# A change to a kernel

A Trainium2 kernel in raw Bass. Each change is traced through the code before it is run; then its result is given, and at the end why.

## The inputs

From the reference program:

~~~python
kernel_name = 'mk_gnn_ffn_d1_gnn_r8_3f4dca'
~~~

The reference program's inputs, by name, type and shape:

~~~text
x: float32 [6250, 256]
src: int32 [100000]
dst: int32 [100000]
L0_gnn_W: float32 [4, 256, 64]
L0_gnn_attn: float32 [4, 128]
L0_gnn_W_out: float32 [256, 256]
L0_ffn_router_w: float32 [8, 256]
L0_ffn_w1: float32 [8, 256, 256]
L0_ffn_b1: float32 [8, 256]
L0_ffn_w2: float32 [8, 256, 256]
L0_ffn_b2: float32 [8, 256]
~~~

## The kernel

This version passes the check below. Parts that the changes do not touch are left out, as marked.

~~~python
from contextlib import ExitStack
import concourse.bass as bass
from concourse import mybir
F32 = mybir.dt.float32
F32R = mybir.dt.float32r
BF16 = mybir.dt.bfloat16
I32 = mybir.dt.int32
U32 = mybir.dt.uint32
ALU = mybir.AluOpType
ACT = mybir.ActivationFunctionType
AX = mybir.AxisListType.X
ENG = mybir.EngineType
P = 128
# ... lines 14 to 16 left out
BT = 16
def gnn_ffn_kernel(nc, x, src, dst, W, attn, W_out, rw, w1, b1, w2, b2, out):
    N, D = x.shape
    E = src.shape[0]
    H, _, DH = W.shape
    NE = rw.shape[0]
    KC = D // P
    HW = DH + 1
    ROW = H * HW
    WIDE = ROW + H
    NB = N // Q
# ... lines 28 to 30 left out
    TILES = (E + (P - 1) * NB) // P
    NBAT = -(-max(TILES, (E + P * NB) // P) // BT)
    NTS = NBAT * BT
    G = -(-(NTS + 1) // P)
    GT = G * P
    QUADS = BT // 4
    RING = 3
    AB = 3
# ... lines 39 to 52 left out
    table = internal("table", (N, ROW))
# ... lines 54 to 59 left out
    with ExitStack() as ctx:
# ... lines 61 to 70 left out
        acc = sb("acc", [P, NB, ROW])
# ... lines 72 to 81 left out
        with ExitStack() as st:
            def s1(name, shape, dt=F32):
                return st.enter_context(nc.sbuf_tensor(name, shape, dt))
# ... lines 85 to 92 left out
            w1raw = s1("w1raw", [P, NE, KC, D])
            rwr = s1("rwr", [NE, D])
            CB_ = 10
            NCK = NB // CB_
            stat = s1("stat", [P, NB, 6])
            mv = s1("mv", [P, NB, 2])
            sd = s1("sd", [P, NB])
            rstd = s1("rstd", [P, NB])
            xnT = s1("xnT", [P, 2, KC, Q])
            hrow = s1("hrow", [P, 4, ROW])
            dN = s1("dN", [P, NB, H])
            dR = s1("dR", [P, NB, H])
            firstI = s1("firstI", [NCH, 1], I32)
            firstF = s1("firstF", [NCH, 1])
            diag1 = s1("diag1", [NCH, NCH])
            bval = s1("bval", [NB, 1])
            onesP = s1("onesP", [P, P])
            cmp1 = s1("cmp1", [NB, NCH])
            cnt = s1("cnt", [NB, 1])
            chF = s1("chF", [NB, 1])
            chI = s1("chI", [NB, 1], I32)
            drowI = s1("drowI", [NB, CH], I32)
            drowF = s1("drowF", [NB, CH])
            cnt2 = s1("cnt2", [NB, 1])
            offF = s1("offF", [NB, 1])
            diag2 = s1("diag2", [NB, NB])
            offR = s1("offR", [P, NB + 1])
            iota0, iota1, nR, cR, scP, pex, dev, eqR, tR, tN, wR, onesR = (
                s1(n, [P, NB]) for n in ("iota0", "iota1", "nR", "cR", "scP", "pex", "dev", "eqR", "tR", "tN", "wR", "onesR"))
            nI = s1("nI", [P, NB], I32)
            mx, r0, r0b, pr0 = (s1(n, [P, 1]) for n in ("mx", "r0", "r0b", "pr0"))
            rotF = s1("rotF", [P, GROUPS * 4])
            iotaG = s1("iotaG", [P, GROUPS * 4])
            rotB = s1("rotB", [P, GROUPS * 4])
            tauC = s1("tauC", [P, G])
# ... lines 128 to 134 stand in the diff
            winF = s1("winF", [P, G, P + 2])
            srcW = s1("srcW", [P, G, P], I32)
            srcF = s1("srcF", [P, G, P])
            rel = s1("rel", [P, G, P])
            relb = s1("relb", [P, G, P], BF16)
            flg = s1("flg", [P, G, P + 1])
            cont, single, contn = (s1(n, [P, G]) for n in ("cont", "single", "contn"))
            vals = s1("vals", [P, G, 9])
            rows = s1("rows", [9, GT])
            rowsI = s1("rowsI", [9, GT], I32)
            padI = s1("padI", [1, 3, P + 2], I32)
            (pads, setup, ident_ok, first_ld, pad_cp, ld_w, ld_r, ld_ffn, ld_w1, dv, d1, m1, ch_ok, drow_ld, d2, m2, e0_ok, dwin_ld,
             swin_ld, st_ok, sd_in, sd_out, rs_ok, xn_ok, w_ok, tr, trc, pr, prc, dN_ok, relT, relTc, srcT, srcTc, valT, valTc, rwT,
             idx_st, sel_ok) = (sem(n) for n in (
                "pads setup ident_ok first_ld pad_cp ld_w ld_r ld_ffn ld_w1 dv d1 m1 ch_ok drow_ld d2 m2 e0_ok dwin_ld "
                "swin_ld st_ok sd_in sd_out rs_ok xn_ok w_ok tr trc pr prc dN_ok relT relTc srcT srcTc valT valTc rwT "
                "idx_st sel_ok").split())
            ld_x = [sem(f"ld_x{c}") for c in range(NCK)]
            row_st = [sem(f"row_st{u}") for u in range(2)]
            xv = x.rearrange("(b p) d -> p b d", p=Q)
            tv = table.rearrange("(b p) w -> p b w", p=Q)
            SPLIT = 112
            def load_x(eng, c):
                b0 = c * CB_
                eng.dma_start(xall[0:SPLIT, b0:b0 + CB_, :], xv[0:SPLIT, b0:b0 + CB_, :]).then_inc(ld_x[c], 16)
                eng.dma_start(xall[SPLIT:Q, b0:b0 + CB_, :], xv[SPLIT:Q, b0:b0 + CB_, :]).then_inc(ld_x[c], 16)
            RELAT, SRCAT, VALAT = 36, 39, 42
            with nc.Block() as block:
                @block.sync
                def _(sp):
                    with nc.allow_non_contiguous_dma(reason="first edge of each chunk"):
                        sp.dma_start(firstI[:, :], dst.rearrange("(c e) -> c e", e=CH)[:, 0:1]).then_inc(first_ld, 16)
                    load_x(sp, 0)
                    load_x(sp, 2)
                    sp.dma_start(dstP[1:E + 1, :].rearrange("(a b) o -> a (b o)", a=16), dst.rearrange("(a b) -> a b", a=16)).then_inc(pad_cp, 16)
# ... lines 170 to 202 left out
                def _(pool):
# ... lines 204 to 214 left out
                    gp.iota(tauC[:], pattern=[[P, G]], base=0, channel_multiplier=1, **imp).then_inc(setup, 1)
                    gp.iota(tau1[:], pattern=[[P, G]], base=1, channel_multiplier=1, **imp).then_inc(setup, 1)
                    gp.iota(tauE[:], pattern=[[P * P, G]], base=-E, channel_multiplier=P, **imp).then_inc(setup, 1)
# ... lines 218 to 220 left out
                    gp.memset(offR[:, NB:NB + 1], float(E)).then_inc(setup, 1)
# ... lines 222 to 226 left out
                    pool.indirect_dma_start(out=drowI[:, :], out_offset=None, in_=dst.rearrange("(c e) -> c e", e=CH),
                                            in_offset=bass.IndirectOffsetOnAxis(ap=chI[:, 0:1], axis=0)).then_inc(drow_ld, 16)
# ... lines 229 to 237 left out
                    for g in range(G):
                        pool.indirect_dma_start(out=win[:, g, :], out_offset=None, in_=dstP[:, :],
                                                in_offset=bass.IndirectOffsetOnAxis(ap=e0I[:, g:g + 1], axis=0)).then_inc(dwin_ld, 16)
                    normal(2)
                    for g in range(G):
                        pool.indirect_dma_start(out=srcW[:, g, :], out_offset=None, in_=srcP[:, :],
                                                in_offset=bass.IndirectOffsetOnAxis(ap=e0I[:, g:g + 1], axis=0)).then_inc(swin_ld, 16)
                    normal(3)
                    normal(4)
                    pool.wait_ge(swin_ld, 16 * G)
                @block.vector
                def _(dve):
                    v = nc.vector
                    n_dv = [0]
                    def link(ins):
                        n_dv[0] += 1
                        ins.then_inc(dv, 1)
                        dve.wait_ge(dv, n_dv[0])
# ... lines 256 to 274 left out
                    for s in range(2):
                        link(v.tensor_tensor(wprod[:, :, :, :], wraw[:, :, :, :],
                                             attb[:, :, s * DH:(s + 1) * DH].unsqueeze(1).to_broadcast([P, KC, H, DH]), ALU.mult))
                        o = wcat[:, :, 0:ROW].rearrange("p c (h w) -> p c h w", h=H)[:, :, :, DH] if s == 0 else wcat[:, :, ROW:WIDE]
                        link(v.tensor_reduce(o, wprod[:, :, :, :], AX, ALU.add))
                    for k in range(KC):
                        link(v.tensor_copy(wcat[:, k, 0:ROW].rearrange("p (h w) -> p h w", h=H)[:, :, 0:DH], wraw[:, k]))
# ... lines 282 to 312 left out
                    link(v.scalar_tensor_tensor(offF[:, :], chF[:, :], float(CH), cnt2[:, :], ALU.mult, ALU.add))
# ... lines 314 to 317 left out
                    link(v.tensor_scalar(nI[:, :], nR[:, :], float(P - 1), None, ALU.add))
# ... lines 319 to 322 left out
                    total = scP[:, NB - 1:NB]
                    link(v.tensor_tensor(pex[:, :], scP[:, :], cR[:, :], ALU.subtract))
                    link(v.tensor_scalar(eqR[:, :], iota1[:, :], total, None, ALU.mult))
                    link(v.scalar_tensor_tensor(dev[:, :], scP[:, :], float(NB), eqR[:, :], ALU.mult, ALU.subtract))
                    link(v.tensor_reduce(mx[:, :], dev[:, :], AX, ALU.max))
                    link(v.scalar_tensor_tensor(eqR[:, :], dev[:, :], mx[:, 0:1], iota1[:, :], ALU.is_equal, ALU.mult))
                    link(v.tensor_reduce(r0[:, :], eqR[:, :], AX, ALU.max))
                    link(v.tensor_scalar(r0b[:, :], r0[:, :], float(NB), -float(NB), ALU.is_ge, ALU.mult))
                    link(v.tensor_tensor(r0[:, :], r0[:, :], r0b[:, :], ALU.add))
                    link(v.scalar_tensor_tensor(eqR[:, :], iota0[:, :], r0[:, 0:1], pex[:, :], ALU.is_equal, ALU.mult))
                    link(v.tensor_reduce(pr0[:, :], eqR[:, :], AX, ALU.add))
                    link(v.tensor_scalar(eqR[:, :], iota0[:, :], r0[:, 0:1], total, ALU.is_lt, ALU.mult))
                    link(v.scalar_tensor_tensor(tR[:, :], pex[:, :], pr0[:, 0:1], eqR[:, :], ALU.subtract, ALU.add))
                    link(v.tensor_tensor(tN[:, :], tR[:, :], cR[:, :], ALU.add))
                    link(v.scalar_tensor_tensor(wR[:, :], tR[:, :], -float(P), offR[:, 0:NB], ALU.mult, ALU.add))
                    tB = lambda a: a[:, :].unsqueeze(1).to_broadcast([P, G, NB])
                    cB = lambda a: a[:, :].unsqueeze(2).to_broadcast([P, G, NB])
                    link(v.tensor_tensor(le1[:, :, :], tB(tR), cB(tauC), ALU.is_le))
                    link(v.tensor_reduce(nle[:, :], le1[:, :, :], AX, ALU.add))
                    link(v.tensor_tensor(le2[:, :, :], tB(tN), cB(tauC), ALU.is_le))
                    link(v.tensor_tensor(le1[:, :, :], le1[:, :, :], le2[:, :, :], ALU.subtract))
                    link(v.tensor_reduce(inn[:, :], le1[:, :, :], AX, ALU.add))
                    link(v.tensor_tensor(le1[:, :, :], le1[:, :, :], tB(wR), ALU.mult))
                    link(v.tensor_reduce(ew[:, :], le1[:, :, :], AX, ALU.add))
                    link(v.tensor_tensor(e0[:, :], inn[:, :], tauE[:, :], ALU.mult))
                    link(v.tensor_tensor(e0[:, :], e0[:, :], ew[:, :], ALU.add))
                    link(v.tensor_scalar(e0[:, :], e0[:, :], float(E), float(E), ALU.add, ALU.min))
                    link(v.tensor_copy(e0I[:, :], e0[:, :]))
                    dve.sem_inc(e0_ok, 1)
                    stats(2)
                    norm(2)
                    link(v.tensor_tensor(le2[:, :, :], tB(tN), cB(tau1), ALU.is_equal))
                    link(v.tensor_reduce(lastT[:, :], le2[:, :, :], AX, ALU.add))
                    link(v.tensor_tensor(le2[:, :, :], tB(tR), cB(tauC), ALU.is_equal))
                    link(v.tensor_reduce(firstT[:, :], le2[:, :, :], AX, ALU.add))
                    link(v.tensor_scalar(jj[:, :], nle[:, :], -1.0, None, ALU.add))
# ... lines 359 to 366 stand in the diff
                        link(v.tensor_copy(blkb[:, :], jI[:, :]))
                        link(v.scalar_tensor_tensor(blkb[:, :], blkb[:, :], -3.0, bmod[:, :], ALU.mult, ALU.add))
                        link(v.tensor_scalar(vals[:, :, col], blkb[:, :], 512.0, None, ALU.mult))
                    link(v.tensor_scalar(vals[:, :, 6], blk[:, :], float(3 * H), None, ALU.mult))
                    link(v.scalar_tensor_tensor(blkb[:, :], jj[:, :], -float(NB), firstT[:, :], ALU.add, ALU.mult))
                    link(v.tensor_scalar(blkb[:, :], blkb[:, :], float(NB - 1), float(ROW), ALU.add, ALU.mult))
                    link(v.tensor_scalar(vals[:, :, 7], blkb[:, :], 0.0, None, ALU.max))
                    link(v.tensor_scalar(rotF[:, :], iotaG[:, :], r0[:, 0:1], None, ALU.add))
                    link(v.tensor_scalar(rotB[:, :], rotF[:, :], float(NB), -float(NB), ALU.is_ge, ALU.mult))
                    link(v.tensor_tensor(rotF[:, :], rotF[:, :], rotB[:, :], ALU.add))
                    link(v.tensor_scalar(rotF[:, :], rotF[:, :], float(NB - 1), float(Q), ALU.min, ALU.mult))
                    link(v.tensor_copy(rotI[:, :, :].rearrange("p g k -> p (g k)"), rotF[0:1, :]))
                    stats(3)
                    norm(3)
                    dve.wait_ge(dwin_ld, 16 * G)
                    link(v.tensor_copy(winF[:, :, :], win[:, :, :]))
                    link(v.tensor_scalar(blkb[:, :], blk[:, :], float(Q), None, ALU.mult))
                    link(v.tensor_tensor(rel[:, :, :], winF[:, :, 1:P + 1], blkb[:, :].unsqueeze(2).to_broadcast([P, G, P]), ALU.subtract))
                    link(v.tensor_scalar(rel[:, :, :], rel[:, :, :], 200.0, None, ALU.min))
                    link(v.tensor_copy(relb[:, :, :], rel[:, :, :]))
                    link(v.tensor_tensor(flg[:, :, 1:P], winF[:, :, 2:P + 1], winF[:, :, 1:P], ALU.not_equal))
                    link(v.memset(flg[:, :, 0:P + 1:P], 0.0))
                    link(v.tensor_scalar(flg[:, :, :], flg[:, :, :], -BIG, None, ALU.mult))
                    dve.sem_inc(st_ok, 1)
                    link(v.tensor_tensor(cont[:, :], winF[:, :, 0], winF[:, :, 1], ALU.is_equal))
                    link(v.tensor_tensor(single[:, :], winF[:, :, 1], winF[:, :, P], ALU.is_equal))
                    link(v.tensor_tensor(contn[:, :], winF[:, :, P], winF[:, :, P + 1], ALU.is_equal))
                    link(v.tensor_tensor(contn[:, :], contn[:, :], lastT[:, :], ALU.is_gt))
                    link(v.tensor_tensor(contn[:, :], contn[:, :], single[:, :], ALU.mult))
                    link(v.tensor_tensor(single[:, :], single[:, :], cont[:, :], ALU.mult))
                    for k, a in enumerate((cont, single, contn)):
                        link(v.tensor_scalar(vals[:, :, k], a[:, :], BIG, -BIG, ALU.mult, ALU.add))
                    link(v.tensor_copy(vals[:, :, 3], rel[:, :, 0]))
                    dve.wait_ge(swin_ld, 16 * G)
                    link(v.tensor_copy(srcF[:, :, :], srcW[:, :, :]))
                    dve.sem_inc(st_ok, 1)
# ... lines 403 to 433 left out
                def _(pe):
# ... lines 435 to 454 left out
                    def turns(a, n, done):
                        for g in range(G):
# ... lines 457 to 481 left out
                def _(act):
                    A = nc.scalar
# ... lines 484 to 490 left out
                    def root(c):
                        b0, b1_ = c * CB_, (c + 1) * CB_
                        act.wait_ge(sd_in, (c + 1) * CB_)
                        A.activation(sd[0:Q, b0:b1_], mv[0:Q, b0:b1_, 1], ACT.Sqrt, bias=eps_sb[0:Q, 0:1]).then_inc(sd_out, 1)
                    def copy_t(b):
# ... lines 496 to 498 left out
                        A.copy(xnT[:, b % 2].rearrange("p k n -> p (k n)"), bank[b % 2][:, 0:KC * Q]).then_inc(trc, 1)
                    def copy_h(b):
# ... lines 501 to 504 left out
                        A.copy(hrow[0:Q, b % 4, :], bank[2 + b % 3][0:Q, 0:ROW]).then_inc(prc, 1)
                        A.copy(dN[0:Q, b, :], bank[2 + b % 3][0:Q, ROW:WIDE]).then_inc(dN_ok, 1)
# ... lines 507 to 514 left out
        with ExitStack() as st:
# ... lines 516 to 519 left out
            agg_ps = st.enter_context(nc.psum_tensor("agg_ps", [P, AB, 512], F32))
            aggf = agg_ps[:, :, :].rearrange("p b c -> p (b c)")
# ... lines 522 to 532 left out
            ring = s2("ring", [P, RING * BT, ROW])
# ... lines 534 to 538 left out
            tabs = s2("tabs", [1, 3, 5, BT], I32)
# ... lines 540 to 577 left out
            S = {n: sem(n) for n in (
                "lk init am zr otc D e eT x1m X CC CBp rho rT arg sc al oh msg rs agg ev "
# ... lines 580 to 584 left out
            WHY = "worked out on the chip from a block number that is at most NB - 1"
            def loads(eng, ap, top_):
                return nc.values_load_multi_w_load_instructions(ap, engines=[eng], min_val=0, max_val=top_,
                                                                skip_runtime_bounds_check_because=WHY)[1]
# ... lines 589 to 598 left out
            with nc.Block() as block:
                @block.sync
                def _(sp):
                    def fetch(b):
# ... lines 603 to 608 left out
                        if b >= 3:
                            sp.wait_ge(S["agg"], BT * (b - 2))
                            sp.wait_ge(S["ev"], BT * (b - 2) - 1)
# ... lines 612 to 616 left out
                        sp.dma_start(tabs[0:1, b % 3], tab_d[:, t0:t0 + BT].unsqueeze(0)).then_inc(fld[r], 16)
                    def load_x(g):
# ... lines 619 to 621 left out
                        rows_ = loads(ENG.SP, rotI[0:1, g, :], (NB - 1) * Q)
                        for i in range(size(g)):
                            sp.dma_start(y[0:Q, u, i, :], x[bass.ds(rows_[i], Q), :]).then_inc(x_ld[u], 16)
                    def store_y(g):
                        u = g % 2
                        sp.wait_ge(S["ya"], YC(g, NE - 1, size(g) - 1))
                        rows_ = loads(ENG.SP, rotI[0:1, g, :], (NB - 1) * Q)
                        for i in range(size(g)):
                            sp.dma_start(out[bass.ds(rows_[i], Q), :], y[0:Q, u, i, :]).then_inc(y_st[u], 16)
                    fetch(0)
                    for it in range(-1, LAST):
                        if it + 2 < NBAT:
# ... lines 634 to 644 left out
                def _(pool):
                    for b in range(NBAT):
                        for k in range(BT):
                            if b >= RING and k % 4 == 0:
                                pool.wait_ge(S["agg"], BT * (b - RING) + k + 4)
                            t = b * BT + k
                            pool.indirect_dma_start(out=ring[:, b % RING * BT + k, :], out_offset=None, in_=table[:, :],
                                                    in_offset=bass.IndirectOffsetOnAxis(ap=srcE[:, t:t + 1], axis=0)).then_inc(gathered[b % RING], 16)
                @block.vector
                def _(dve):
                    v = nc.vector
                    n_lk = [0]
                    def link(ins):
                        n_lk[0] += 1
                        ins.then_inc(S["lk"], 1)
                        dve.wait_ge(S["lk"], n_lk[0])
# ... lines 661 to 668 left out
                    def onehot(b, q):
                        free = BT * b + 4 * q - 4 * OHQ + 4
                        if free > 0:
                            dve.wait_ge(S["agg"], free)
# ... lines 673 to 676 left out
                        k0 = b % RING * BT
                        dve.wait_ge(S["D"], b + 1)
                        link(v.tensor_reduce(dsum[:, :], D_ps.rearrange("p (c s) -> p c s", s=3), AX, ALU.add))
                        dve.wait_ge(gathered[b % RING], 16 * BT * (b // RING + 1))
                        zv = dsum[:, :].rearrange("p (k h) -> p k h", h=H)
                        link(v.tensor_tensor(zv, ring4[:, k0:k0 + BT, :, DH], zv, ALU.add))
                        v.scalar_tensor_tensor(eC[:, :], dsum[:, :], 0.2, dsum[:, :], ALU.mult, ALU.max).then_inc(S["e"], 1)
                    def inside(b):
                        kf, kr = flags[:, b % 2, 0:P], flags[:, b % 2, 1:P + 1]
                        dve.wait_ge(S["eT"], b + 1)
                        pair_(v.tensor_tensor_scan(FR[:, 0:P], kf, eT_ps, -BIG, ALU.add, ALU.max),
                              v.tensor_tensor_scan(FR[:, 2 * P - 1:P - 1:-1], kr[:, ::-1], eT_ps[:, ::-1], -BIG, ALU.add, ALU.max))
                        v.tensor_tensor(Xm[:, :, :], FR[:, P - 1:P + 1].unsqueeze(2).to_broadcast([ZW, 2, BT]), kmask[:, :, :],
                                        ALU.mult).then_inc(S["x1m"], 1)
                    def across(b):
                        m, cur = masks[:, b % 2], EX[:, b % 2]
                        a, ga, gb = m[:, 0, :], m[:, 1, :], m[:, 2, :]
                        dve.wait_ge(S["X"], b + 1)
                        pair_(v.tensor_tensor_scan(cur[:, 0, 1:BT + 1], ga[:, 0:BT], X_ps[:, 0, :], cur[:, 0, 0:1], ALU.add, ALU.max),
                              v.tensor_tensor_scan(cur[:, 1, BT - 1::-1], gb[:, BT - 1::-1], X_ps[:, 1, ::-1], -BIG, ALU.add, ALU.max))
                        link(v.scalar_tensor_tensor(tt_[:, :], cur[:, 0, 0:1], cur[:, 1, 0:1], a[:, 0:1], ALU.subtract, ALU.subtract))
                        pair_(v.tensor_tensor(CC[:, 0, :], cur[:, 0, 0:BT], a[:, 0:BT], ALU.add),
                              v.tensor_tensor(CC[:, 1, :], cur[:, 1, 1:BT + 1], a[:, 1:BT + 1], ALU.add))
                        pair_(v.tensor_copy(EX[:, (b + 1) % 2, 0, 0:1], cur[:, 0, BT:BT + 1]),
                              v.tensor_scalar(DG[:, :], ident[0:H, 0:H], tt_[:, 0:1], 0.0, ALU.mult, ALU.min))
                        v.tensor_scalar(ohF[:, :], iotaR[0:H, :], m[:, 3, 0:1], None, ALU.is_equal).then_inc(S["CC"], 1)
                    def whole(b):
                        kf, kr = flags[:, b % 2, 0:P], flags[:, b % 2, 1:P + 1]
                        dve.wait_ge(S["CBp"], b + 1)
                        pair_(v.tensor_tensor(Xm[:, :, :], C_ps, kmask[:, :, :], ALU.mult),
                              v.tensor_copy(scA[:, :], sc_ps))
                        link(v.tensor_reduce(CB[:, :], Xm[:, :, :], AX, ALU.add))
                        pair_(v.tensor_tensor_scan(f2[:, :], kf, eT_ps, CB[:, 0:1], ALU.add, ALU.max),
                              v.tensor_tensor_scan(r2[:, ::-1], kr[:, ::-1], eT_ps[:, ::-1], CB[:, 1:2], ALU.add, ALU.max))
                        v.tensor_tensor(rho[:, :], f2[:, :], r2[:, :], ALU.max).then_inc(S["rho"], 1)
# ... lines 712 to 723 stand in the diff
                        if q == 0:
                            dve.wait_ge(S["al"], 2 * (b + 1))
                        m = ring4[:, k0:k0 + 4, :, 0:DH]
                        al = alpha_ps[:, 4 * H * q:4 * H * (q + 1)].rearrange("p (k h) -> p k h", h=H).unsqueeze(3)
                        v.tensor_tensor(m, m, al.to_broadcast([P, 4, H, DH]), ALU.mult).then_inc(S["msg"], 1)
                    def edges(it, k):
                        b = it + 1
                        if k == 2 and 0 <= it < NBAT:
                            if b < NBAT:
                                dve.wait_ge(S["D"], b + 1)
                            onehot(it, 3)
                        if b >= NBAT:
                            return
                        if k in (4, 8, 15):
                            onehot(b, {4: 0, 8: 1, 15: 2}[k])
                        if k == 15 and b >= 1:
                            rescale(b)
                        if k == 2:
                            front(b)
                        elif k == 3:
                            inside(b)
                        elif k == 5:
                            across(b)
                        elif k == 7:
# ... lines 748 to 756 stand in the diff
                        n, j0 = size(g), g * GB
                        dve.wait_ge(S["ev"], tiles_of(g))
                        link(v.tensor_scalar(den[0:Q, 0:n, :], acc4[0:Q, j0:j0 + n, :, DH], 1e-8, None, ALU.add))
                        link(v.reciprocal(rden[0:Q, 0:n, :], den[0:Q, 0:n, :]))
                        if g > 0:
                            dve.wait_ge(S["tu"], TC(g - 1, 1))
                        v.tensor_tensor(xn[0:Q, 0:n, :].rearrange("p b (h w) -> p b h w", h=H), acc4[0:Q, j0:j0 + n, :, 0:DH],
                                        rden[0:Q, 0:n, :].unsqueeze(3).to_broadcast([Q, n, H, DH]), ALU.mult).then_inc(S["on"], 1)
                    def residual(g, part):
                        u, blocks = g % 2, parts(g)[part]
                        i0, n = blocks[0], len(blocks)
                        dve.wait_ge(x_ld[u], bytes_of(g))
                        dve.wait_ge(S["pj"], TC(g, part))
                        yb_ = y[0:Q, u, i0:i0 + n, :]
                        v.tensor_tensor(yb_, yb_, ob1[0:Q, 0:n * D].rearrange("p (b d) -> p b d", d=D), ALU.add).then_inc(S["x1"], 1)
                        dve.wait_ge(S["x1"], TC(g, part))
                        for i in blocks:
                            link(v.bn_stats(stat[0:Q, i, :], y[0:Q, u, i, :]))
                    def variance(g):
                        n = size(g)
                        m_, v_, s_ = mv[0:Q, 0:n, 0], mv[0:Q, 0:n, 1], stat[0:Q, 0:n, :]
                        pair_(v.tensor_tensor(m_, s_[:, :, 1], s_[:, :, 4], ALU.add),
                              v.tensor_tensor(v_, s_[:, :, 1], s_[:, :, 4], ALU.subtract))
                        pair_(v.tensor_scalar(m_, m_, 0.5, None, ALU.mult),
                              v.tensor_tensor(v_, v_, v_, ALU.mult))
                        pair_(v.tensor_tensor(s_[:, :, 2], s_[:, :, 2], s_[:, :, 5], ALU.add),
                              v.tensor_scalar(v_, v_, 0.25, None, ALU.mult))
                        v.scalar_tensor_tensor(v_, s_[:, :, 2], 1.0 / D, v_, ALU.mult, ALU.add).then_inc(S["va"], 1)
                    def norm(g):
                        u, n = g % 2, size(g)
                        dve.wait_ge(S["sq"], g + 1)
                        link(v.reciprocal(rstd[0:Q, 0:n], sd[0:Q, 0:n]))
                        for i in range(n):
                            v.tensor_scalar(xn[0:Q, i, :], y[0:Q, u, i, :], mv[0:Q, i, 0:1], rstd[0:Q, i:i + 1], ALU.subtract, ALU.mult).then_inc(S["xk"], 1)
                    def split_x(g, part):
# ... lines 792 to 808 left out
                    def differences(g):
                        n = size(g)
                        first = top[0:Q, 0:n, 0:1]
                        link(v.tensor_copy(topf[0:Q, 0:n, :], topi[0:Q, 0:n, 0:2]))
                        link(v.tensor_tensor(dif[0:Q, 0:n, 0:NE], lg[0:Q, 0:n, :], first.to_broadcast([Q, n, NE]), ALU.subtract))
                        v.tensor_tensor(dif[0:Q, 0:n, NE:NE + 2], top[0:Q, 0:n, 0:2], first.to_broadcast([Q, n, 2]), ALU.subtract).then_inc(S["dif"], 1)
# ... lines 815 to 910 left out
                def _(pe):
                    T = nc.tensor
                    def d_of_edges(b, half):
                        if half == 0:
# ... lines 915 to 919 left out
                                pe.wait_ge(S["oh"], QUADS * b - 1)
                        at = loads(ENG.PE, tabs[0:1, b % 3, 2, 8 * half:8 * half + 8], (NB - 1) * 3 * H)
                        for j in range(8):
                            t = 8 * half + j
                            m = T.matmul(D_ps[:, t * 3 * H:(t + 1) * 3 * H], OT[:, t * P:(t + 1) * P], d3[:, bass.ds(at[j], 3 * H)],
                                         start=True, stop=True)
                        if half == 1:
                            m.then_inc(S["D"], 1)
                    def chain(b, k):
                        if k == 3:
                            pe.wait_ge(S["e"], b + 1)
                            T.transpose(eT_ps, eC[:, :], ident[:]).then_inc(S["eT"], 1)
                        elif k == 5:
                            pe.wait_ge(S["x1m"], b + 1)
                            pe.wait_ge(S["oh"], QUADS * b + 1)
                            T.matmul(kbank[0:H, P:P + 2 * BT], sel[:, :], Xm[:, :, :].rearrange("p s k -> p (s k)"), start=True, stop=True).then_inc(S["X"], 1)
                        elif k == 7:
                            pe.wait_ge(S["CC"], b + 1)
                            T.matmul(kbank[0:ZW, P + 32:P + 64], selT[:, :], CC[:, :, :].rearrange("p s k -> p (s k)"), start=True, stop=True)
                            T.matmul(sc_ps, ohF[:, :], DG[:, :], start=True, stop=True).then_inc(S["CBp"], 1)
                        elif k == 9:
                            pe.wait_ge(S["rho"], b + 1)
                            pe.wait_ge(S["oh"], QUADS * b + 2)
                            T.transpose(rT_ps, rho[:, :], ident[0:ZW, 0:ZW]).then_inc(S["rT"], 1)
                    half = {}
                    def bank_of_tiles(b, h):
                        if h == 0:
                            pe.wait_ge(fld[b % RING], fetched(b))
                        half["at"] = loads(ENG.PE, tabs[0:1, b % 3, 0, 8 * h:8 * h + 8], (AB - 1) * 512)
                    def aggregate(b, k):
                        t, q = b * BT + k, k // 4
                        if k % 4 == 0:
                            pe.wait_ge(S["msg"], QUADS * b + q + 1)
                            pe.wait_ge(S["oh"], QUADS * b + q + 1)
                        if k == 0 and b > 0:
# ... lines 955 to 962 stand in the diff
                        if k in (0, 1) and it + 1 < NBAT:
                            d_of_edges(it + 1, k)
                        if k % 8 == 7:
                            b, h = (it, 1) if k == 7 else (it + 1, 0)
                            if 0 <= b < NBAT:
                                bank_of_tiles(b, h)
                    def edges(it, k):
                        if it + 1 < NBAT:
                            chain(it + 1, k)
                        if 0 <= it < NBAT:
                            aggregate(it, k)
                    def exact(out_, lhs, rhs):
                        terms = [(lo, hi2) for (_, lo), (hi2, _) in zip(lhs, rhs)]
                        terms += [(hi, lo2) for (hi, _), (_, lo2) in zip(lhs, rhs)]
                        terms += [(hi, hi2) for (hi, _), (hi2, _) in zip(lhs, rhs)]
                        for j, (a, b_) in enumerate(terms):
                            t = T.matmul(out_, a, b_, start=j == 0, stop=j == len(terms) - 1)
                        return t
                    def hidden(g, e, f):
                        u, w = g % 2, size(g) * Q + size(g) * Q % 2
                        if e == 0 and f == 0:
                            pe.wait_ge(S["init"], 4)
                            pe.wait_ge(S["ul"], TC(g, len(parts(g)) - 1))
                        if HC(g, e, f) > 2:
                            pe.wait_ge(S["gl"], HC(g, e, f) - 2)
                        fs = slice(f * P, (f + 1) * P)
                        exact(hbank[f][:, 0:w], [(w1h[:, e, k, fs], w1l[:, e, k, fs]) for k in range(KC)],
                              [(xTh[:, u, k, 0:w], xTl[:, u, k, 0:w]) for k in range(KC)]).then_inc(S["h1"], 1)
                    def output(g, e, i):
                        last = size(g) - 1
                        if i == 0:
                            pe.wait_ge(S["gl"], HC(g, e, 1))
                            if e > 0:
                                pe.wait_ge(S["ya"], YC(g, e - 1, 2 if last == 2 else 0))
                            elif g > 0:
# ... lines 998 to 1088 left out
                            if e == 0:
                                weights(g)
                            elif e == 1 and three:
                                bias(g, 1)
                        elif j == 3:
                            output(g, e, 1)
                        elif j == 4 and three:
                            output(g, e, 2)
                        elif j == 5 and e == 0:
                            bias(g, 0)
                    for it in range(-1, LAST):
                        p, s0 = place(it)
                        for k in range(BT):
                            edges(it, k)
                            s = s0 + k
                            if p is not None and 0 <= p < GROUPS:
                                experts(p, s)
                            if p is not None and p + 1 < GROUPS:
                                if s // 6 == NE - 1 and s % 6 in (0, 2):
                                    hidden(p + 1, 0, s % 6 // 2)
                                prepare(p + 1, s)
                            ahead(it, k)
                @block.scalar
                def _(act):
                    A = nc.scalar
                    accf = acc[:, :, :].rearrange("p b c -> p (b c)")
                    half = {}
                    def evacuate(b, k):
                        t, h = b * BT + k, k // 8
                        if k == 0:
                            act.wait_ge(fld[b % RING], fetched(b))
                        if k % 8 == 0:
                            part = slice(8 * h, 8 * h + 8)
                            half["zero"] = loads(ENG.Activation, tabs[0:1, b % 3, 1, part], (AB - 1) * 512)
                            half["from"] = loads(ENG.Activation, tabs[0:1, b % 3, 4, part], (AB - 1) * 512)
                            half["to"] = loads(ENG.Activation, tabs[0:1, b % 3, 3, part], (NB - 1) * ROW)
# ... lines 1125 to 1137 stand in the diff
                        A.copy(acc[:, NB - 1, :], agg_ps[:, (NB - 1) % AB, 0:ROW]).then_inc(S["ev"], 1)
                    def weigh(b):
                        k0 = b % RING * BT
                        act.wait_ge(S["arg"], b + 1)
                        if b > 0:
                            act.wait_ge(S["msg"], QUADS * b)
                            act.wait_ge(S["rs"], b - 1)
                        A.activation(alpha_ps, arg[:, :], ACT.Exp).then_inc(S["al"], 1)
                        A.activation(ring4[:, k0:k0 + BT, :, DH], arg[:, :].rearrange("p (k h) -> p k h", h=H), ACT.Exp).then_inc(S["al"], 1)
                        A.activation(sc[:, :], scA[:, :], ACT.Exp).then_inc(S["sc"], 1)
                    def gelu(g, e, f):
                        w = size(g) * Q
                        act.wait_ge(S["h1"], HC(g, e, f))
                        if 8 * g + e >= 2:
                            g2, e2 = (g, e - 2) if e >= 2 else (g - 1, e + NE - 2)
                            act.wait_ge(S["y2"], YC(g2, e2, size(g2) - 1))
                        A.activation(hT[:, e % 2, f, 0:w], hbank[f][:, 0:w], ACT.Gelu, bias=b1_sb[:, e, f:f + 1]).then_inc(S["gl"], 1)
                    def prepare(g, s):
                        u, n = g % 2, size(g)
                        if s == 11 or (s == 17 and n == 3):
                            part = 0 if s == 11 else 1
                            blocks = parts(g)[part]
                            act.wait_ge(S["tt"], TC(g, part))
                            if part == 1:
                                act.wait_ge(S["pj"], TC(g, 0))
                            elif g > 0:
                                act.wait_ge(S["yb"], TC(g - 1, len(parts(g - 1)) - 1))
                            A.copy(oT[:, 0:len(blocks)].rearrange("p b k c -> p (b k c)"), ob1[:, 0:len(blocks) * KC * Q]).then_inc(S["oc"], 1)
                        elif s == 25:
                            act.wait_ge(S["va"], g + 1)
                            if g > 0:
                                act.wait_ge(S["xk"], NC_(g - 1))
                            A.activation(sd[0:Q, 0:n], mv[0:Q, 0:n, 1], ACT.Sqrt, bias=eps_sb[0:Q, 0:1]).then_inc(S["sq"], 1)
                        elif s == 29 or (s == 31 and n == 3):
                            part = 0 if s == 29 else 1
                            blocks = parts(g)[part]
                            c0, m = blocks[0] * Q, len(blocks)
                            act.wait_ge(S["tu"], TC(g, part))
                            if g >= 2:
                                act.wait_ge(S["h1"], 2 * NE * (g - 1))
                                act.wait_ge(S["rt"], g - 1)
                            A.copy(xTh[:, u, :, c0:c0 + m * Q].rearrange("p k (b c) -> p b k c", c=Q),
                                   ob1[:, 0:m * KC * Q].rearrange("p (b k c) -> p b k c", k=KC, c=Q)).then_inc(S["uh"], 1)
                        elif s == 42:
                            act.wait_ge(S["dif"], g + 1)
                            A.activation(ex[0:Q, 0:n, :], dif[0:Q, 0:n, :], ACT.Exp).then_inc(S["exr"], 1)
                    def weights(g):
                        act.wait_ge(S["ct"], g + 1)
                        act.wait_ge(S["pj"], TC(g, len(parts(g)) - 1))
                        A.copy(cT[:, 0:size(g) * Q], ob1[0:NE, 0:size(g) * Q]).then_inc(S["cc"], 1)
                    for it in range(-1, LAST):
                        p, s0 = place(it)
                        for k in range(BT):
                            if 0 <= it < NBAT:
                                evacuate(it, k)
                            elif it == NBAT and k == 0:
                                evacuate_last()
                            if k == 10 and it + 1 < NBAT:
                                weigh(it + 1)
                            if p is None:
                                continue
                            s = s0 + k
                            if p + 1 < GROUPS:
# ... lines 1201 to 1207 stand in the diff
                                elif e == NE and p + 1 < GROUPS:
                                    gelu(p + 1, 0, f)
_INS = ['x', 'src', 'dst', 'L0_gnn_W', 'L0_gnn_attn', 'L0_gnn_W_out', 'L0_ffn_router_w', 'L0_ffn_w1', 'L0_ffn_b1', 'L0_ffn_w2', 'L0_ffn_b2']
_OUTS = [((6250, 256), 'float32')]
def kernel(**inputs):
    import numpy as _np
    import concourse.bacc as _bacc
    from concourse import mybir as _mybir
    from concourse.bass_utils import run_bass_kernel_spmd as _run
    nc = _bacc.Bacc("TRN2", target_bir_lowering=False, num_devices=1)
    arrays, args = {}, []
    for name in _INS:
        a = _np.ascontiguousarray(inputs[name])
        arrays[f"in_{name}_dram"] = a
        args.append(nc.dram_tensor(f"in_{name}_dram", a.shape, _mybir.dt.from_np(a.dtype), kind="ExternalInput").ap())
    for i, (shape, dtype) in enumerate(_OUTS):
        dt = _mybir.dt.from_np(_np.dtype(dtype))
        args.append(nc.dram_tensor(f"out_{i}_dram", shape, dt, kind="ExternalOutput").ap())
    gnn_ffn_kernel(nc, *args)
    r = _run(nc, [arrays], core_ids=[0])
    got = tuple(r.results[0][f"out_{i}_dram"] for i in range(len(_OUTS)))
    return got[0]
~~~

## The check

Each version is built for the chip and then run in the instruction-level simulator with its race detector on. The run must end, and the outputs must be finite and agree with the reference within bounds. A version can fail by a data race, a semaphore race, a deadlock, NaN or inf, wrong values, a read of memory that it has not written, or a refusal by the build. The simulator fills memory that was never written with NaN and refuses most reads of bytes that still belong to an earlier tile.

## Change 1, to the kernel above

~~~diff
--- before.py
+++ after.py
@@ -128,7 +128,7 @@
             tauE = s1("tauE", [P, G])
             tau1 = s1("tau1", [P, G])
             le1, le2 = (s1(n, [P, G, NB]) for n in ("le1", "le2"))
-            nle, inn, ew, lastT, firstT, e0, jj, bmod, blk, blkb = (s1(n, [P, G]) for n in ("nle", "inn", "ew", "lastT", "firstT", "e0", "jj", "bmod", "blk", "blkb"))
+            nle, inn, ew, lastT, firstT, e0, jj, jnext, bmod, blk, blkb = (s1(n, [P, G]) for n in ("nle", "inn", "ew", "lastT", "firstT", "e0", "jj", "jnext", "bmod", "blk", "blkb"))
             e0I = s1("e0I", [P, G], I32)
             jI = s1("jI", [P, G], I32)
             win = s1("win", [P, G, P + 2], I32)
@@ -359,8 +359,9 @@
                     link(v.tensor_scalar(blk[:, :], jj[:, :], r0[:, 0:1], None, ALU.add))
                     link(v.tensor_scalar(blkb[:, :], blk[:, :], float(NB), -float(NB), ALU.is_ge, ALU.mult))
                     link(v.tensor_tensor(blk[:, :], blk[:, :], blkb[:, :], ALU.add))
-                    for col, more in ((4, 0.0), (5, 1.0), (8, 2.0)):
-                        link(v.tensor_scalar(bmod[:, :], jj[:, :], more, None, ALU.add))
+                    link(v.tensor_tensor(jnext[:, :], jj[:, :], lastT[:, :], ALU.add))
+                    for col, a, more in ((4, jj, 0.0), (5, jnext, 1.0), (8, jj, 2.0)):
+                        link(v.tensor_scalar(bmod[:, :], a[:, :], more, None, ALU.add))
                         link(v.tensor_scalar(blkb[:, :], bmod[:, :], 171.0, None, ALU.mult))
                         link(v.tensor_copy(jI[:, :], blkb[:, :]))
                         link(v.tensor_scalar(jI[:, :], jI[:, :], 9, None, ALU.arith_shift_right))
@@ -712,12 +713,14 @@
                     def argument(b):
                         dve.wait_ge(S["rT"], b + 1)
                         v.tensor_tensor(arg[:, :], eC[:, :], rT_ps, ALU.subtract).then_inc(S["arg"], 1)
+                    first = {}
+                    def bank_of_first(b):
+                        first["at"] = loads(ENG.DVE, tabs[0:1, b % 3, 0, 0:4], (AB - 1) * 512)[0]
                     def rescale(b):
-                        pb = loads(ENG.DVE, tabs[0:1, b % 3, 0, 0:4], (AB - 1) * 512)
                         dve.wait_ge(S["sc"], b + 1)
                         dve.wait_ge(S["agg"], BT * b)
-                        dve.wait_ge(S["zr"], BT * b)
-                        a = aggf[:, bass.ds(pb[0], ROW)].rearrange("p (h w) -> p h w", h=H)
+                        dve.wait_ge(S["zr"], BT * b - 1)
+                        a = aggf[:, bass.ds(first["at"], ROW)].rearrange("p (h w) -> p h w", h=H)
                         v.tensor_tensor(a, a, sc[:, :].unsqueeze(2).to_broadcast([P, H, HW]), ALU.mult).then_inc(S["rs"], 1)
                     def message(b, q):
                         k0 = b % RING * BT + 4 * q
@@ -748,9 +751,11 @@
                             whole(b)
                         elif k == 9:
                             argument(b)
-                        elif k == 10 and b + 1 < NBAT:
+                        elif k == 10 and b >= 1:
+                            bank_of_first(b)
+                        if k == 10 and b + 1 < NBAT:
                             transposed_onehot(b + 1)
-                        elif 11 <= k <= 14:
+                        if 11 <= k <= 14:
                             message(b, k - 11)
                     acc4 = acc[:, :, :].rearrange("p b (h w) -> p b h w", h=H)
                     def divide(g):
@@ -955,8 +960,8 @@
                             pe.wait_ge(S["rs"], b)
                         if t == 0:
                             pe.wait_ge(S["am"], 1)
-                        else:
-                            pe.wait_ge(S["zr"], t)
+                        elif t > 1:
+                            pe.wait_ge(S["zr"], t - 1)
                         T.matmul(aggf[:, bass.ds(half["at"][k % 8], ROW)], oh[:, (4 * b + q) % OHQ, k % 4, :], ring[:, b % RING * BT + k, :],
                                  start=False, stop=True, skip_group_check=True).then_inc(S["agg"], 1)
                     def ahead(it, k):
@@ -1125,13 +1130,13 @@
                         if t == 0:
                             act.wait_ge(S["am"], 1)
                         else:
-                            act.wait_ge(S["zr"], t)
+                            act.wait_ge(S["agg"], t)
                             if t > 1:
                                 act.wait_ge(S["ev"], t - 1)
+                            A.copy(accf[:, bass.ds(half["to"][k % 8], ROW)], aggf[:, bass.ds(half["from"][k % 8], ROW)]).then_inc(S["ev"], 1)
+                            act.wait_ge(S["ev"], t)
+                            act.wait_ge(S["zr"], t)
                         A.copy(aggf[:, bass.ds(half["zero"][k % 8], ROW)], zc[:, 0:1].to_broadcast([P, ROW])).then_inc(S["zr"], 1)
-                        if t > 0:
-                            act.wait_ge(S["agg"], t)
-                            A.copy(accf[:, bass.ds(half["to"][k % 8], ROW)], aggf[:, bass.ds(half["from"][k % 8], ROW)]).then_inc(S["ev"], 1)
                     def evacuate_last():
                         act.wait_ge(S["agg"], NTS)
                         act.wait_ge(S["ev"], NTS - 1)
@@ -1201,7 +1206,7 @@
                                 prepare(p + 1, s)
                             if s == 1 and 0 <= p < GROUPS:
                                 weights(p)
-                            if s % 6 in (0, 2):
+                            if s % 6 in (1, 3):
                                 e, f = s // 6 + 1, s % 6 // 2
                                 if e < NE and 0 <= p < GROUPS:
                                     gelu(p, e, f)
~~~

### Trace

**Step 1. Inventory.**
- Hunk 1: a `jnext` tile `[P, G]` F32 is added in setup.
- Hunk 2: `jnext = jj + lastT`. Column 5, the bank that ACT zeroes, becomes (j + 1 + last) mod 3 in place of (j + 1) mod 3.
- Hunk 3: the `rescale` register load moves to `bank_of_first`. Its `zr` wait falls from 16b to 16b-1.
- Hunk 4: `bank_of_first(b)` is called at k = 10, and two `elif` become `if`.
- Hunk 5: PE tile t waits `zr` >= t-1 (t > 1) where it waited t.
- Hunk 6: ACT copies bank `from` before it zeroes bank `zero`; waits on `agg`, `ev` and `zr` move.
- Hunk 7: `gelu` moves from s % 6 in (0, 2) to (1, 3).

**Step 2. `jnext`, space and arithmetic.** `lastT` and `jj` are linked on DVE before `link(v.tensor_tensor(jnext...` runs. N = 6250 and Q = 125 (128 does not divide 6250; Q's line is left out) suggest NB = 50, and the logic below needs only NB. Growth is 4·G bytes per partition, a handful. With j = 49 and last = 1, bmod is 51; 51·171 = 8721, shifted by 9 gives 17, remainder 0. With 50: 8550 gives 16, remainder 2. The division by 3 stays exact. The operands are F32 in SBUF with equal shapes, so they are legal.

**Step 3. Does PE find its bank zeroed?** `lastT` is 1 where tN equals t+1, so on the last tile of a block. The last tile of block j zeroes bank j+2; other tiles of block j zero bank j+1. Take block j whose first tile is t. Its bank was zeroed at the last tile of block j-2, at most t-2, and again on non-last tiles of block j-1, also at most t-2. PE's `pe.wait_ge(S["zr"], t - 1)` covers zeros 0 to t-2. At t = 1 there is no `zr` wait; with block 0 longer than one tile, PE stays in bank 0, set up under `am`. The memset behind `am` is left out, but the earlier version also read bank 2 at t = 1 with no ACT zero to it before, so it must reach past bank 0. Blocks with at least one tile are assumed here; the lines computing `cR` are left out.

**Step 4. Can PE and ACT meet in a bank?** While ACT works on t, `zr` is at most t, so PE may run up to tile t+1. ACT's `agg` >= t means tiles below t are done. The copy reads bank j-1; PE is in j or j+1. The zero goes to j+1 if t is not last, when tile t+1 is still in j; or to j+2 if t is last, when tile t+1 is in j+1. The three banks stay apart, so this pairing holds.

**Step 5. `rescale`.** It runs for b at it = b-1, k = 15, on the bank of tile 16b. Zeros to that bank are at most 16b-2, covered by `zr` >= 16b-1. The zero of tile 16b-1 goes one bank further, and ACT's copy at 16b reads one bank behind. PE holds tile 16b for `rs`. No conflict follows. `bank_of_first` reads `tabs` slot b % 3 at k = 10; `inside` at k = 3 has by then read flags for the same batch, though the load waits themselves are in lines left out. Slot reuse waits for `agg` of batch b, later. The `if` chain at k = 10 runs the load and then `transposed_onehot`; k in 11 to 14 still reaches `message`.

**Step 6. `gelu`.** s % 6 in (1, 3) gives f = 0, 1 by `s % 6 // 2`. The largest slot is 45 of 48. It waits `h1`, which PE issues at slots 0 and 2 (for the p+1 case the line is printed). At s = 1 `weights` now precedes `gelu`, and at 25 and 31 `prepare` already preceded it in program order. Nothing printed makes `ct` or `va` depend on that later `gelu`, but PE's full expert schedule is left out, so some doubt remains.

**Step 7. ACT against itself.** The new order for t > 0 is: wait `agg` >= t, wait `ev` >= t-1, copy from bank j-1, wait `ev` >= t, wait `zr` >= t, zero. Copy then zero is ordered by `act.wait_ge(S["ev"], t)`. Zero after zero is ordered by `zr` >= t. The remaining pair is zero t-1 followed by copy t: can copy t read the bank that zero t-1 writes?
- t-1 not last: zero wrote j+1, copy t reads j-1. Distinct.
- t-1 last, with t opening block j+1: zero wrote j+2, which is j-1; copy t reads j. Distinct.
- t-1 is the last real tile and t is a padding tile: `nle` stays NB, so j stays NB-1. Zero t-1 wrote (j+2) mod 3. Copy t reads column 8, also (j+2) mod 3. The same bank.

**Step 8. Do padding tiles exist?** NTS rounds up to whole batches of 16 over at least (E + (P-1)·NB)//P, the bound with every block wasting P-1 slots. Real tiles waste about half a tile per block. Padding is then some 26 tiles, and for ordinary data there is padding whatever E is.

With total = 806, say, and j = 49: tile 805 has tN = 806, so `lastT` = 1 and it zeroes bank 51 mod 3 = 0. Tile 806 has j = 49, `from` = 51 mod 3 = 0, `to` = row NB-1. It copies bank 0.

**Step 9. What orders those two?** Copy 806 waits `agg` >= 806 and `ev` >= 805. `agg` 806 comes from PE tile 805, which waited only `zr` >= 804. The zero of tile 805 is the increment to 806, awaited only after the copy, by `act.wait_ge(S["zr"], t)`. `loads` and `fld` bring in no `zr` that recent, and no `rescale` that ACT has waited for before the copy covers that count. So a read after write on one engine has no semaphore between. The Trainium skill's VectorE page says a same-engine read after write without a semaphore can be stale, and reports the same for a ScalarE accumulator output used by the next op. This kernel itself waits on ACT's own `ev` before overlapping copies, so its rule is that such pairs need a wait. In the old order zero wrote j+1 and the copy read j-1, never the same bank.

The value is harmless: row NB-1 is overwritten by `evacuate_last`, ordered by `ev` >= NTS-1. The fault is therefore the unordered access alone.

**Step 10. Weighing.** The bank rotation, PE's looser wait and `rescale` hold. The zero of the last real tile against the copy of the first padding tile is unordered on every schedule, and addresses are equal. A data race on `agg_ps` is the forecast. The doubt is whether the detector counts ACT's own order, and whether a hidden line adds a wait.

Verdict before the run: it fails with a data race (chance of passing: 30 in 100).

### Result

The version failed with a data race.

~~~text
RaceCondition: Single-core race (core 0)
READ(agg_ps) without proper synchronization with prior op WRITE(agg_ps) which is Activation instruction #2266, but this READ is only synchronized with Activation instructions through #2265.
Prior Instruction I-51696 : ACT TensorCopy out=[dt.float32@agg_ps_set:R[Activation_tmp_51699][[1536, 128], [1, 260]]] in=[dt.float32@zc_set:[[1, 128], [0, 260]]]  update:S[e_zr]++1
Current Instruction I-51757 : ACT TensorCopy out=[dt.float32@acc_set:R[Activation_tmp_51764][[13000, 128], [1, 260]]] in=[dt.float32@agg_ps_set:R[Activation_tmp_51760][[1536, 128], [1, 260]]]  update:S[e_ev]++1
~~~

## Trying a fix

Steps 7 to 9 found this fault: I-51696, updating `e_zr`, is the zero of one tile, and I-51757, updating `e_ev`, the next tile's copy. The copy is synchronized through #2265, one short of the zero, #2266. The wait `zr` >= t has to come before that copy.

~~~diff
--- before.py
+++ after.py
@@ -1134,7 +1134,7 @@
                             if t > 1:
                                 act.wait_ge(S["ev"], t - 1)
+                            act.wait_ge(S["zr"], t)
                             A.copy(accf[:, bass.ds(half["to"][k % 8], ROW)], aggf[:, bass.ds(half["from"][k % 8], ROW)]).then_inc(S["ev"], 1)
                             act.wait_ge(S["ev"], t)
-                            act.wait_ge(S["zr"], t)
                         A.copy(aggf[:, bass.ds(half["zero"][k % 8], ROW)], zc[:, 0:1].to_broadcast([P, ROW])).then_inc(S["zr"], 1)
                     def evacuate_last():
~~~

Zeros 0 to t-1 give exactly t increments, all issued earlier on ACT, so `zr` >= t before copy t orders it after zero t-1 and cannot deadlock. The later zero t stays behind the same wait. PE's looser wait and the copy-first order remain. No space or count changes. The remaining risk is a second fault in the tail, where `evacuate_last` reads bank 1 and padding tiles touch banks 0 and 2, or in the left-out expert schedule. Chance of passing: 87 in 100.

The patched version passed the check.

The run confirms that the moved wait cures the race in the simulator; the patched version was not run on a chip. The wait binds at each tile past the first, though the banks meet at one pair, so copies give up their freedom from the preceding zero. Copy-before-zero and the looser PE wait stay. "has to come before that copy" is too strong: keeping the two banks apart would serve as well. In the try, "padding tiles touch banks 0 and 2" holds for ACT's copies and zeros only: PE's matmuls of the padding tiles should go to the bank of block NB-1, bank 1, which `evacuate_last` reads after `agg` >= NTS. The lines that carry `vals` to `tab_d` are left out, so this reading is inferred.

## Why change 1 failed

The deciding rule comes from the message: a read must be synchronized with the earlier write of the same bytes, even on one engine. Before the change, `act.wait_ge(S["zr"], t)` stood ahead of both the zero and the copy of tile t, so the previous zero was covered. The zero of tile t itself went to bank j + 1 and the copy read bank j - 1, so that pair needed no wait.

On a chip only the checker objects: the copy lands in row NB-1, which `evacuate_last` overwrites after `ev` >= NTS-1, and both accesses are ScalarE's, so no two engines collide here. Whether ScalarE would really read stale PSUM here is not run.

The trace in hindsight. Steps 7 to 9 decided it. One detail of Step 6 is false: `prepare` did not already precede that `gelu` at 25 and 31, since the call for f = 0 stood at slots 24 and 30 before the change and now follows `prepare`; the verdict does not rest on it. Step 4 is also false where it says that the three banks stay apart: on the last tile of a block the zero goes to j+2, the bank j-1 that the copy of that tile reads, and that pair is ordered by `ev` >= t. After the last real tile, PE's tile t+1 stays in bank j and not j+1. PE's bank still differs from both of ACT's, so the pairing of PE and ACT holds. The message's stride of 13000 over 260 confirms the inferred NB = 50. Step 8's total of 806 tiles remains an estimate, and the message names no tile; the finding needs only that padding follows the real tiles. Step 10's doubt is settled: the detector does not count ACT's queue order as synchronization, and no hidden wait covers the pair. The patched version passed with the looser PE wait, the `rescale` wait and the `gelu` move untouched, so they hold together in the simulator, though no run tested one of them alone; Steps 5 and 6 rested partly on left-out lines.

To carry over. When the index of a rotating bank changes, or a wait between two accesses of one engine moves, compute the written and read banks for each pair that the wait used to order. Include the last real item and any padding after it, where the base index stops advancing.
